# A change to a kernel

A Trainium2 kernel in raw Bass. Each change is traced through the code before it is run; then its result is given, and at the end why.

## The inputs

From the reference program:

~~~python
kernel_name = 'mk_seq_postln_d1_jaxref_r4_b7ea01'
_drawn_inputs = setup_inputs
def setup_inputs(seed: int=0):
    np.random.seed(seed)
    _w = jnp.asarray
    def _L0_attn_setup():
        import jax, jax.numpy as jnp
        import numpy as np
        key = jax.random.key(seed)
        k1, k2, k3 = jax.random.split(key, 3)
        B, S, D, N = (2, 512, 256, 16)
        H = D // N
        x = jax.random.normal(k1, (B, S, D), dtype=jnp.float32)
        W_qkv = jax.random.normal(k2, (N, D, 3 * H), dtype=jnp.float32) / np.sqrt(D).astype(np.float32)
        W_out = jax.random.normal(k3, (N, H, D), dtype=jnp.float32) / np.sqrt(D).astype(np.float32)
        return {'x': x, 'W_qkv': W_qkv, 'W_out': W_out}
    _L0_attn_in = _L0_attn_setup()
    def _L0_ffn_setup():
        import jax, jax.numpy as jnp
        import numpy as np
        B, S, D = (4, 512, 256)
        P = 9
        DM = D // 4
        EPS = 1e-05
        def _mix(x, mix_kernel):
            xp = jnp.pad(x, ((0, 0), (1, 1), (0, 0)))
            return mix_kernel[0] * xp[:, :-2] + mix_kernel[1] * xp[:, 1:-1] + mix_kernel[2] * xp[:, 2:]
        def _layernorm(h, gamma, beta):
            mu = jnp.mean(h, axis=-1, keepdims=True)
            var = jnp.var(h, axis=-1, keepdims=True)
            return (h - mu) * jax.lax.rsqrt(var + EPS) * gamma + beta
        key = jax.random.key(seed)
        ks = jax.random.split(key, 12)
        sc_in = 1.0 / np.sqrt(D)
        sc_mid = 1.0 / np.sqrt(DM)
        return {'x': jax.random.normal(ks[0], (B, S, D), dtype=jnp.float32), 'mix_kernel': jax.random.normal(ks[1], (3, D), dtype=jnp.float32) * 0.5, 'W1': jax.random.normal(ks[2], (P, D, DM), dtype=jnp.float32) * sc_in, 'b1': jnp.zeros((P, DM), dtype=jnp.float32), 'W2': jax.random.normal(ks[3], (P, DM, D), dtype=jnp.float32) * sc_mid, 'b2': jnp.zeros((P, D), dtype=jnp.float32), 'Wo1': jax.random.normal(ks[4], (D, DM), dtype=jnp.float32) * sc_in, 'bo1': jnp.zeros((DM,), dtype=jnp.float32), 'Wo2': jax.random.normal(ks[5], (DM, P), dtype=jnp.float32) * sc_mid, 'bo2': jnp.zeros((P,), dtype=jnp.float32), 'gamma': jnp.ones((D,), dtype=jnp.float32), 'beta': jnp.zeros((D,), dtype=jnp.float32)}
    _L0_ffn_in = _L0_ffn_setup()
    _d = {'L0_attn_x': _L0_attn_in['x'], 'L0_attn_W_qkv': _L0_attn_in['W_qkv'], 'L0_attn_W_out': _L0_attn_in['W_out'], 'L0_ffn_mix_kernel': _L0_ffn_in['mix_kernel'], 'L0_ffn_W1': _L0_ffn_in['W1'], 'L0_ffn_b1': _L0_ffn_in['b1'], 'L0_ffn_W2': _L0_ffn_in['W2'], 'L0_ffn_b2': _L0_ffn_in['b2'], 'L0_ffn_Wo1': _L0_ffn_in['Wo1'], 'L0_ffn_bo1': _L0_ffn_in['bo1'], 'L0_ffn_Wo2': _L0_ffn_in['Wo2'], 'L0_ffn_bo2': _L0_ffn_in['bo2'], 'L0_ffn_gamma': _L0_ffn_in['gamma'], 'L0_ffn_beta': _L0_ffn_in['beta']}
    _x0 = _d['L0_attn_x']
    _d['L0_attn_x'] = jax.random.normal(jax.random.fold_in(jax.random.key(seed), 1), (8, 1024, 256), dtype=_x0.dtype)
    del _x0
    return _d
def setup_inputs(seed=0):
    import zlib
    import numpy as np
    out = dict(_drawn_inputs(seed))
    spreads = {'L0_ffn_b1': (0.0, 0.1),
     'L0_ffn_b2': (0.0, 0.1),
     'L0_ffn_bo1': (0.0, 0.1),
     'L0_ffn_bo2': (0.0, 0.1),
     'L0_ffn_gamma': (1.0, 0.2),
     'L0_ffn_beta': (0.0, 0.1)}
    factors = {}
    for name, (base, spread) in spreads.items():
        noise = np.random.default_rng([zlib.crc32(name.encode()), seed]).standard_normal(out[name].shape)
        drawn = base * np.exp(spread * noise) if base else spread * noise
        out[name] = jnp.asarray(drawn.astype(out[name].dtype))
    for name, factor in factors.items():
        out[name] = (out[name] * factor).astype(out[name].dtype)
    return out
~~~

## The kernel

This version passes the check below. Parts that the changes do not touch are left out, as marked.

~~~python
from contextlib import ExitStack
import concourse.bass as bass
from concourse import mybir
ALU = mybir.AluOpType
ACT = mybir.ActivationFunctionType
AX_X = mybir.AxisListType.X
F32 = mybir.dt.float32
BF16 = mybir.dt.bfloat16
P = 128
BATCH, SEQ, D = 8, 1024, 256
HEADS, HD = 16, 16
KC = D // P
TILES = SEQ // P
CHUNK = 512
CHUNKS = SEQ // CHUNK
CT = CHUNK // P
QUAD = 4
QUADS = HEADS // QUAD
SLOTS = BATCH * QUADS
PARTS = 3
TERMS = [(0, 0), (0, 1), (0, 2), (1, 0), (1, 1), (2, 0)]
TROWS = len(TERMS) * HD
# ... lines 23 to 26 left out
VW = 28
# ... lines 28 to 30 left out
RUNS = 64
# ... lines 32 to 34 left out
PATHS, DM = 9, 64
WEIGHT_DMAS = 16 * (4 + 3 * KC + 2 * ((PATHS + 1) * DM // P - 1) + 5)
# ... lines 37 to 44 left out
RBANKS = 2
LOADS = 16 * (2 * len(TERMS) + 1)
AHEAD = 5
# ... lines 48 to 51 left out
    eng.affine_select(out=tile[:, :], in_=tile[:, :], compare_op=ALU.not_equal, fill=1.0,
                      base=0, pattern=[[-1, P]], channel_multiplier=1).then_inc(done, 1)
# ... lines 54 to 57 left out
def load_piece(sp, quads, qk_parts, v_rows, b, j, first, end):
    qs, ks, vq, loaded = quads
    for d in range(first, end):
        if d == 2 * len(TERMS):
            sp.dma_start(vblocks(vq)[:, j, :, :].rearrange("p t v -> p (t v)"), v_quads(v_rows, b)[j])\
                .then_inc(loaded[j], 16)
            return
        i = d // 2
        dst, r, part = ((qs, 0, TERMS[i][0]), (ks, HEADS * HD, TERMS[i][1]))[d % 2]
        r += j * QUAD * HD
        sp.dma_start(dst[i:TROWS:len(TERMS), j, :, :],
                     qk_parts[b, r:r + QUAD * HD, part, :].rearrange("(n h) s -> h n s", h=HD))\
            .then_inc(loaded[j], 16)
def load_quad(sp, quads, qk_parts, v_rows, b, j):
    load_piece(sp, quads, qk_parts, v_rows, b, j, 0, 2 * len(TERMS) + 1)
class Maxima:
    def __init__(self, nc, ctx, consts, quads):
        def sem(name):
            return ctx.enter_context(nc.semaphore(name))
        self.ident, self.ident16, self.mask16 = consts
        self.qs, self.ks = quads[0], quads[1]
# ... lines 79 to 109 left out
    def rows(self, pe, unit, j, i):
        heads, qt = UNITS[i]
        q = slice(qt * P, (qt + 1) * P)
        for mask, products in self.banks(unit, i):
            for k, (out, h, s) in enumerate(products):
                wide = out.shape[1]
# ... lines 116 to 127 left out
    def turn(self, pe, ps_x, e):
        pe.transpose(ps_x, self.mx[:, e, :, :].rearrange("p n t -> p (n t)"), self.ident[:, :])\
          .then_inc(self.max_t, 1)
# ... lines 131 to 143 left out
    def send(self, sp, t, j):
        sp.wait_ge(self.max_split, 4 * t + 4)
# ... lines 146 to 152 stand in the diff
        def pb(name, shape, dt):
            return ctx.enter_context(nc.psum_tensor(name, shape, dt))
        def sem(name):
# ... lines 156 to 161 stand in the diff
        wqk = sb("p_wqk", [P, KC, QKM, P], F32)
        x_rows = x_in[:, :, :].rearrange("p (c t) d -> p c t d", c=CHUNKS)
        x_t = sb("p_x_t", [P, CHUNKS, KC, CHUNK], F32)
        cuts = [0]
        for size in (CHUNKS * QKM * PARTS * CHUNK // 2, CHUNKS * QUADS * CT * QUAD * VW):
            cuts.append(cuts[-1] + size)
        parts, v_sb = (space[:, a:b] for a, b in zip(cuts, cuts[1:]))
        parts = parts.bitcast(BF16).rearrange("p (c m i q) -> p c m i q", c=CHUNKS, m=QKM, i=PARTS)
# ... lines 170 to 172 left out
        ps_qk = pb("p_ps_qk", [P, QKM, CHUNK], F32)
        ps_v = pb("p_ps_v", [P, 2, D], F32)
        ps_m = pb("p_ps_m", [P, RBANKS, CHUNK], F32)
        ps_x = ps_m[0:QUAD * TILES, 1, 0:P]
        def ahead(b, c, s):
# ... lines 178 to 184 stand in the diff
        x_loaded = [sem(f"p_x_loaded{c}") for c in range(CHUNKS)]
        xt_made = sem("p_xt_made")
# ... lines 187 to 189 left out
        hi_done = sem("p_hi_done")
        rest_done = sem("p_rest_done")
# ... lines 192 to 209 stand in the diff
                        sp.wait_ge(lo_done, u * QKM + m + 1)
                        sp.dma_start(qk_parts[b, m * P:(m + 1) * P, :, c * CHUNK:(c + 1) * CHUNK],
                                     parts[:, c, m, :, :]).then_inc(parts_stored[c], 16)
                    sp.wait_ge(v_kept, 2 * u + 2)
                    half = CT * QUAD * VW
                    sp.dma_start(v_quads(v_rows, b)[:, :, c * half:(c + 1) * half].rearrange("j p x -> p j x"),
                                 v_sb[:, c, :, :, :].rearrange("p j t v -> p j (t v)"))\
                        .then_inc(v_stored[c], 16)
                PLAN = {(2, 0): (0, 0, 3), (2, 1): (0, 3, 6), (3, 0): (0, 6, 9), (3, 1): (0, 9, 13),
                        (4, 0): (1, 0, 3), (4, 1): (1, 3, 6), (5, 0): (1, 6, 9), (5, 1): (1, 9, 13),
# ... lines 220 to 237 stand in the diff
                    sp.wait_ge(parts_stored[c], 16 * QKM)
# ... lines 239 to 259 stand in the diff
                        pool.wait_ge(parts_stored[c], 16 * QKM * b)
                        for m in range(QKM):
                            pool.wait_ge(mid_done, u * QKM + m + 1)
# ... lines 263 to 269 stand in the diff
                for c in range(CHUNKS):
                    dve.memset(v_sb[:, c, :, :, :].rearrange("p j t (n v) -> p (j t) n v", v=HD)
# ... lines 272 to 282 stand in the diff
                        def unit(s):
                            if ahead(b, c, s):
                                v, i = ahead(b, c, s)
                                maxima.take(dve, ps_m[:, :, :], v, v, i)
                                if v and i == TURN:
                                    maxima.split(dve, ps_x, 0)
                        def remain(m):
                            if not isinstance(u, int) or u:
                                dve.wait_ge(lo_done, (u - 1) * QKM + m + 1)
                            dve.wait_ge(hi_done, u * QKM + m + 1)
# ... lines 293 to 299 left out
                        unit(3)
                        unit(4)
                        unit(5)
                        remain(2)
# ... lines 304 to 309 stand in the diff
                for b in range(AHEAD, BATCH):
                    turn(b)
            @block.scalar
            def _(act):
# ... lines 314 to 319 stand in the diff
                def middle(u, c, m):
                    act.wait_ge(rest_done, u * QKM + m + 1)
                    act.activation(parts[:, c, m, 1, :], rest[:, m, :], ACT.Copy).then_inc(mid_done, 1)
                def keep_v(u, c, r):
                    act.wait_ge(v_made, 2 * u + r + 1)
                    for k in range(2):
                        kept = act.activation(
                            v_sb[:, c, :, 2 * r:2 * r + 2, (3 * k + 1) * HD:(3 * k + 3) * HD],
                            ps_v[:, :, :].rearrange("p t (j k v) -> p j t k v", j=QUADS, k=2)[:, :, :, k, :],
                            ACT.Copy)
                    kept.then_inc(v_kept, 1)
                def turn(b, last):
# ... lines 332 to 337 stand in the diff
                            middle(u - 1, 1 - c, QKM - 1)
                        act.wait_ge(parts_stored[c], 16 * QKM * b)
                        high(u, c, 0)
                        high(u, c, 1)
# ... lines 342 to 366 stand in the diff
                        pe.wait_ge(xt_kept, KC * (b * CHUNKS + c) + k)
                    for t in range(CT):
                        ins = pe.transpose(ps_t[:, t * P:(t + 1) * P],
                                           x_rows[:, c, t, k * P:(k + 1) * P], ident[:, :])
                    ins.then_inc(xt_made, 1)
# ... lines 372 to 377 stand in the diff
                        pe.wait_ge(loaded[1], LOADS)
                    if v and i == TURN:
                        maxima.turn(pe, ps_x, 0)
                    if v and i == TURN + 1:
                        pe.wait_ge(maxima.max_split, 2)
                    maxima.rows(pe, ps_m[:, :, :], v, i)
                def turn(b, end):
                    for c in range(CHUNKS):
                        u = b * CHUNKS + c
                        ahead_of = (b, c + 1) if c + 1 < CHUNKS else None if end else (b + 1, 0)
                        def unit(s):
                            if ahead(b, c, s):
                                rows(*ahead(b, c, s))
# ... lines 391 to 396 stand in the diff
                            last.then_inc(qk_made, 1)
                        def values(r):
                            if not isinstance(u, int) or u or r:
                                pe.wait_ge(v_kept, 2 * u + r)
                            for t in range(2):
                                for k in range(KC):
                                    s = (2 * r + t) * P
                                    last = pe.matmul(ps_v[:, t, :].rearrange("p (n h) -> p n h", h=HD),
# ... lines 405 to 410 stand in the diff
                        pe.wait_ge(xt_kept, KC * (u + 1))
                        product(0)
                        unit(1)
                        product(1)
# ... lines 415 to 429 stand in the diff
                with pe.Fori(1, AHEAD) as b:
                    turn(b, False)
                for b in range(AHEAD, BATCH):
                    turn(b, b == BATCH - 1)
class Residual:
    def __init__(self, nc, ctx, inputs, x, heads_out):
        def sb(name, shape):
            return ctx.enter_context(nc.sbuf_tensor(name, shape, F32))
        def sem(name):
            return ctx.enter_context(nc.semaphore(name))
        self.x_in, self.a_in, _ = inputs
# ... lines 441 to 445 left out
        self.wsum = sb("a_wsum", [P, HD])
        self.sums = sb("a_sums", [P, P])
        self.inv = sb("a_inv", [P, 2, P])
        self.inv_in = sb("a_inv_in", [P, HEADS, TILES, QI])
        self.in_loaded = sem("a_in_loaded")
        self.aw_sb = sb("a_aw_sb", [P, TILES, D])
# ... lines 452 to 528 left out
class Head:
    def __init__(self, nc, ctx):
        def sb(name, shape):
            return ctx.enter_context(nc.sbuf_tensor(name, shape, F32))
        def sem(name):
            return ctx.enter_context(nc.semaphore(name))
        sizes = [TILES * D, TILES * D, KC * (SEQ + 2), KC * SEQ, KC * SEQ]
        self.space = sb("h_space", [P, sum(sizes)])
# ... lines 537 to 550 left out
        self.const_made = sem("f_head_const")
# ... lines 552 to 556 left out
        self.xt_made = sem("f_xt_made")
# ... lines 558 to 564 left out
    def constants(self, pool):
        pool.memset(self.half[:, :], -0.5).then_inc(self.const_made, 1)
        for k in range(KC):
            pool.memset(self.x1_t[:, k, 0:SEQ + 2:SEQ + 1], 0.0).then_inc(self.const_made, 1)
# ... lines 569 to 574 left out
    def normalize(self, dve):
# ... lines 576 to 585 left out
        dve.tensor_scalar(self.ve_a[:, :], self.mv_a[:, :, 1], EPS, None, ALU.add).then_inc(self.ve_done, 1)
# ... lines 587 to 592 left out
    def transposes(self, pe, bank, g, k, ident):
# ... lines 594 to 596 left out
        ins.then_inc(self.xt_made, 1)
    def mix(self, dve, banks, mixk):
        for g in range(CHUNKS):
            for k in range(KC):
                dve.wait_ge(self.xt_made, KC * g + k + 1)
                dve.tensor_copy(self.x1_t[:, k, 1 + g * CHUNK:1 + (g + 1) * CHUNK], banks[KC * g + k])\
                   .then_inc(self.xt_kept, 1)
        for k in range(KC):
# ... lines 605 to 608 left out
            dve.scalar_tensor_tensor(out=self.mixa[:, k, :], in0=self.x1_t[:, k, 1:SEQ + 1],
                                     scalar=mixk[:, 1, k:k + 1], in1=self.mixa[:, k, :],
                                     op0=ALU.mult, op1=ALU.add).then_inc(self.chain, 1)
            dve.wait_ge(self.chain, 3 + k)
# ... lines 613 to 619 stand in the diff
        def pb(name, shape, dt):
            return ctx.enter_context(nc.psum_tensor(name, shape, dt))
        def sem(name):
# ... lines 623 to 629 stand in the diff
        COLS = [len(heads) * ((qt + 1) * P + P) for heads, qt in UNITS]
        WIDTHS = [160 + min(CHUNK, (c + 1) * CHUNK - kt * P) for c, kt in STEPS]
        ENDS = []
        for st in range(NST):
            due = sum(COLS) * sum(WIDTHS[:st + 1]) // sum(WIDTHS)
            ENDS.append(sum(sum(COLS[:i + 1]) <= due for i in range(NU)))
        SHARE = [range(a, b) for a, b in zip([0] + ENDS, ENDS)]
        PB = 3
# ... lines 638 to 645 stand in the diff
        ps_x = ps_m[0:QUAD * TILES, TURN % 2, 1, 0:P]
        scores = sem("a_scores")
        exps = [sem(f"a_exps{e}") for e in range(2)]
# ... lines 649 to 659 stand in the diff
            return [i for i, a in zip(share, at) if a == g]
        def step_shape(st):
# ... lines 662 to 664 left out
        with nc.Block() as block:
            @block.sync
            def _(sp):
                def turn(b, last):
                    for j in range(QUADS):
                        t = QUADS * b + j
                        later = not (isinstance(b, int) and b == 0)
                        if later or j:
                            before, jb = (b, j - 1) if j else (b - 1, QUADS - 1)
                            if not (last and j):
                                sp.wait_ge(pv_done, NST * t)
                                load_quad(sp, quads, qk_parts, v_rows, before + 1, jb)
                            residual.send_out(sp, before, jb)
                        if not (last and j == QUADS - 1):
                            maxima.send(sp, t + 1, (j + 1) % QUADS)
                        if later and j == 1:
                            residual.load_sums(sp, b - 1)
                            if not (isinstance(b, int) and b == 1):
                                residual.store_sum(sp, b - 2)
                            residual.load_inputs(sp, b - 1)
                            if last:
                                head.load(sp, residual)
# ... lines 687 to 692 stand in the diff
                    turn(b, False)
# ... lines 694 to 710 stand in the diff
                        for st, (c, kt) in enumerate(STEPS):
                            if kt < c * CT:
                                continue
                            pool.wait_ge(exps[1], 2 * (NST * t + st + 1))
                            pool.sem_inc(mask_turn, 1)
                            tile = probs[:, st % PB, :, 0:P]
                            pool.affine_select(out=tile, in_=tile, compare_op=ALU.is_ge, fill=0.0, base=0,
                                               pattern=[[0, QUAD], [1, P]], channel_multiplier=-1)\
                                .then_inc(masked, 1)
                            if st == CT - 1 and j == QUADS - 1 and not (isinstance(b, int) and b == 0):
                                residual.add_tiles(pool, b - 1, PIECE[0])
                            if st == CT - 1 and j == 0 and not (isinstance(b, int) and b < 2):
                                residual.add_tiles(pool, b - 2, PIECE[1])
                            if st == CT - 1 and j == QUADS - 2 and last:
                                head.scale(pool)
                turn(0, False)
                turn(1, False)
                with pool.Fori(2, BATCH - 1) as b:
# ... lines 729 to 731 left out
            def _(act):
                def keep_o(t, e, c, gone):
# ... lines 734 to 736 left out
                    runs = CHUNK // RUNS
# ... lines 738 to 744 left out
                def turn(b):
                    for j in range(QUADS):
                        t = QUADS * b + j
                        for st, (c, kt) in enumerate(STEPS):
                            off, width = step_shape(st)
                            if st >= PB or not (isinstance(t, int) and t == 0):
                                act.wait_ge(pv_done, NST * t + st - PB + 1)
                            for h in range(QUAD):
                                n = QUAD * st + h
                                act.wait_ge(scores, QUAD * NST * t + n + 1)
                                act.activation(probs[:, st % PB, h, 0:width], ps_s[:, n % BANKS, 0:width],
                                               ACT.Exp, scale=SCALE).then_inc(exps[h % 2], 1)
                            if st == 0 and not (isinstance(t, int) and t == 0):
# ... lines 758 to 766 stand in the diff
                keep_o(SLOTS - 1, (QUADS - 1) % 2, 1, sent_before(BATCH - 1, QUADS - 1))
            @block.vector
            def _(dve):
                def turn(b, last):
                    for j in range(QUADS):
                        t = QUADS * b + j
                        more = not (last and j + 2 >= QUADS)
                        after = not (last and j == QUADS - 1)
                        later = not (isinstance(b, int) and b == 0)
                        for st in range(NST):
                            if more:
                                for i in SHARE[st]:
                                    maxima.take(dve, ps_m[:, i % 2, :, :], t + 2, j % 2, i)
                                    if i == TURN:
                                        maxima.split(dve, ps_x, t + 1)
                            elif after and st == 0:
                                maxima.split(dve, ps_x, t + 1)
# ... lines 784 to 792 stand in the diff
                head.normalize(dve)
                head.mix(dve, [ps_m[:, i // RBANKS, i % RBANKS, :] for i in range(CHUNKS * KC)], mixk)
            @block.tensor
            def _(pe):
                def rows(v, j, i):
                    pe.wait_ge(maxima.rows_max, NU * v + i - 1)
                    if i == TURN + 2:
                        pe.wait_ge(maxima.max_split, 4 * v - 2)
# ... lines 801 to 813 stand in the diff
                    pe.wait_ge(exps[1], 2 * (NST * t + st + 1))
                    if kt >= c * CT:
# ... lines 816 to 824 left out
                def turn(b, last):
                    for j in range(QUADS):
# ... lines 827 to 831 left out
                        pe.wait_ge(maxima.max_sent, 16 * PARTS * (t + 1))
                        if more:
                            pe.wait_ge(loaded[jm], LOADS * (b + 1 + (j + 2) // QUADS))
                        for st, (c, kt) in enumerate(STEPS):
# ... lines 836 to 847 left out
                            if st == 1 and after and not more:
                                pe.wait_ge(maxima.rows_max, NU * SLOTS)
# ... lines 850 to 864 left out
def feed_stage(nc, residual, head, weights, w_loaded, out):
    with ExitStack() as ctx:
        def sb(name, shape, dt):
            return ctx.enter_context(nc.sbuf_tensor(name, shape, dt))
        def pb(name, shape, dt):
            return ctx.enter_context(nc.psum_tensor(name, shape, dt))
        def sem(name):
            return ctx.enter_context(nc.semaphore(name))
        w1_sb, w2_sb, wo2_sb, bias, mixk, row = weights
        PATHS, DM = w1_sb.shape[2] - 1, w1_sb.shape[3]
# ... lines 875 to 877 left out
        ones = sb("f_ones", [P, P], F32)
# ... lines 879 to 909 left out
        ps_o = pb("f_ps_o", [P, 2, 2, D], F32)
# ... lines 911 to 913 left out
        const_done = sem("f_const_done")
# ... lines 915 to 924 left out
        xt_made = head.xt_made
# ... lines 926 to 942 left out
        stored = sem("f_stored")
# ... lines 944 to 963 left out
                def turn(b, e, last):
                    if not isinstance(b, int) or b + 2 < BATCH:
                        sp.wait_ge(x1_done, CHUNKS * (b + 1))
                        load_aw(b + 2, e)
                    if not (isinstance(b, int) and b == 0):
                        for c in range(CHUNKS):
                            store(b - 1, c)
# ... lines 971 to 1019 left out
                def turn(b, e, last):
                    first = isinstance(b, int) and b == 0
                    for c in range(CHUNKS):
                        n = CHUNKS * b + c
                        if not first:
                            finish(norms(b, c, last))
                        if c == 0 and not last:
                            scale_a(1 if first else norms(b, c, last) + 2)
                        if c:
                            add_beta(n - 1, e, 0)
                        elif not first:
                            add_beta(n - 1, 1 - e, 1)
# ... lines 1032 to 1315 left out
    HANDED.update(x=x, w_qkv=w_qkv)
# ... lines 1317 to 1320 left out
    HANDED.update(qk_parts=qk_parts, v_rows=v_rows, load_weights=load_weights)
def feed(nc, division, inputs, load_in, weights, w_loaded, out):
    w1_sb, w2_sb, wo2_sb, bias, mixk, wout_sb, row = weights
    x, w_qkv, qk_parts, v_rows, load_weights = \
        (HANDED[k] for k in ("x", "w_qkv", "qk_parts", "v_rows", "load_weights"))
    with ExitStack() as ctx:
        residual = Residual(nc, ctx, inputs, x, division.heads_out)
        head = Head(nc, ctx)
        with ExitStack() as inner:
            def sb(name, shape, dt):
                return inner.enter_context(nc.sbuf_tensor(name, shape, dt))
# ... lines 1332 to 1334 left out
            qs = sb("s_qs", [P, QUADS, QUAD, SEQ], BF16)
            ks = sb("s_ks", [P, QUADS, QUAD, SEQ], BF16)
# ... lines 1337 to 1345 stand in the diff
        'L0_ffn_gamma', 'L0_ffn_beta']
def layer(nc, x, w_qkv, w_out, mix_kernel, w1, b1, w2, b2, wo1, bo1, wo2, bo2, gamma, beta, out):
    qk_parts = nc.dram_tensor("qk_parts", (BATCH, 2 * HEADS * HD, PARTS, SEQ), BF16).ap()
    v_rows = nc.dram_tensor("v_rows", (BATCH, TILES, P, HEADS * VW), F32).ap()
    inv_rows = nc.dram_tensor("inv_rows", (QUAD, SEQ), F32).ap()
    heads_out = nc.dram_tensor("heads_out", (BATCH, SEQ, D), F32).ap()
    PATHS, _, DM = w1.shape
# ... lines 1353 to 1355 left out
    with ExitStack() as ctx:
        def sb(name, shape, dt, stack=ctx):
            return stack.enter_context(nc.sbuf_tensor(name, shape, dt))
# ... lines 1359 to 1362 left out
        mixk = sb("f_mixk", [P, 3, KC], F32)
        wout_sb = sb("f_wout", [P, HEADS * HD // P, D], F32)
        row = sb("f_row", [1, 2 * D + PATHS], F32)
        x_in = sb("f_x_in", [P, TILES, D], F32)
        a_in = sb("f_a_in", [P, TILES, D], F32)
        w_loaded = ctx.enter_context(nc.semaphore("f_w_loaded"))
        in_loaded = ctx.enter_context(nc.semaphore("f_in_loaded"))
        def load_in(sp, b):
            sp.dma_start(x_in[:, :, :], x[b].rearrange("(t p) d -> p t d", p=P)).then_inc(in_loaded, 16)
            sp.dma_start(a_in[:, :, :], heads_out[b].rearrange("(t p) d -> p t d", p=P)).then_inc(in_loaded, 16)
        def load_weights(sp):
            sp.dma_start(wout_sb[:, :, :], w_out.rearrange("(a n) h d -> (n h) a d", n=P // HD))\
                .then_inc(w_loaded, 16)
            for i, v in enumerate((gamma, beta)):
                sp.dma_start(row[:, i * D:(i + 1) * D], v.rearrange("(a d) -> a d", a=1)).then_inc(w_loaded, 16)
            sp.dma_start(row[:, 2 * D:2 * D + PATHS], bo2.rearrange("(a d) -> a d", a=1)).then_inc(w_loaded, 16)
            for k in range(KC):
                rows = slice(k * P, (k + 1) * P)
                sp.dma_start(w1_sb[:, k, 0:PATHS, :], w1[:, rows, :].rearrange("p d m -> d p m"))\
                    .then_inc(w_loaded, 16)
                sp.dma_start(w1_sb[:, k, PATHS, :], wo1[rows, :]).then_inc(w_loaded, 16)
                sp.dma_start(mixk[:, :, k], mix_kernel[:, rows].rearrange("t d -> d t"),
                             allow_slow_non_contiguous=True).then_inc(w_loaded, 16)
            for m in range(LAST):
                sp.dma_start(w2_sb[:, m, :], w2[2 * m:2 * m + 2].rearrange("q m d -> (q m) d"))\
                    .then_inc(w_loaded, 16)
                sp.dma_start(bias[:, m:m + 1],
                             b1[2 * m:2 * m + 2].rearrange("q (m o) -> (q m) o", o=1)).then_inc(w_loaded, 16)
            sp.dma_start(w2_sb[0:DM, LAST, :], w2[PATHS - 1]).then_inc(w_loaded, 16)
            sp.dma_start(w2_sb[DM:X2, LAST, :], b2).then_inc(w_loaded, 16)
# ... lines 1393 to 1396 left out
        with ExitStack() as inner:
# ... lines 1398 to 1401 left out
            ks = sb("a_ks", [P, QUADS, QUAD, SEQ], BF16, inner)
            vq = sb("a_vq", [P, QUADS, TILES, QUAD, VW], F32, inner)
            loaded = [inner.enter_context(nc.semaphore(f"a_loaded{j}")) for j in range(QUADS)]
# ... lines 1405 to 1423 left out
~~~

## The check

Each version is built for the chip and then run in the instruction-level simulator with its race detector on. The run must end, and the outputs must be finite and agree with the reference within bounds. A version can fail by a data race, a semaphore race, a deadlock, NaN or inf, wrong values, a read of memory that it has not written, or a refusal by the build. The simulator fills memory that was never written with NaN and refuses most reads of bytes that still belong to an earlier tile. The race detector takes semaphore waits and drains, with what follows from them, as order. Queue order serves between TensorE's matmuls and transposes, except in the row-tile case below; on another engine it does not order a compute instruction's write after an earlier compute instruction's read, whatever the distance. It also counts as data races, when nothing orders them, two engines on one PSUM bank and 32-partition quadrant, reads included; two matmuls from different row tiles of one tiling mode into one bank and quadrant; and two Pool instructions in which different Q7 cores both read or both write the same 16 partitions, the cores being counted from each operand's start partition. A wait on an engine's compute instruction covers its earlier compute instructions. Most reads of SBUF or PSUM bytes last written under another tensor's name are refused, padding included.

## Change 1, to the kernel above

~~~diff
--- before.py
+++ after.py
@@ -146,7 +146,8 @@
         for i in range(PARTS):
             sp.dma_start(self.qs[TROWS + i:TROWS + i + 1, j, :, :].rearrange("o n (t q) -> o (n t) q", q=P),
                          self.mrow[:, i, :]).then_inc(self.max_sent, 16)
-def project_stage(nc, x, w_qkv, qk_parts, v_rows, maxima, load_weights, x_in, space, consts, quads):
+def project_stage(nc, x, w_qkv, qk_parts, v_rows, residual, maxima, weights, stored, head, x_in,
+                  consts, quads):
     with ExitStack() as ctx:
         def sb(name, shape, dt):
             return ctx.enter_context(nc.sbuf_tensor(name, shape, dt))
@@ -156,6 +157,11 @@
             return ctx.enter_context(nc.semaphore(name))
         ident, ident16, mask16 = consts
         ks, vq, loaded = quads[1:]
+        wout, load_weights, weights_loaded = weights
+        parts_stored, v_stored = stored
+        space = head.space
+        ones = residual.aw_sb[:, 0, 0:P]
+        wide = residual.inv_in[:, :, 0, :]
         QKM = 2 * HEADS * HD // P
         HPC = P // HD
         w = sb("p_w", [P, KC, HEADS, 3 * HD], F32)
@@ -178,7 +184,7 @@
             k = (CHUNKS * (b - AHEAD) + c) * STEPS_IN + s if isinstance(b, int) else -1
             return divmod(k, NU) if 0 <= k < 2 * NU else None
         w_loaded = sem("p_w_loaded")
-        w_packed = sem("p_w_packed")
+        w_packed = [sem(f"p_w_packed{c}") for c in range(KC)]
         ident_done = sem("p_ident_done")
         const_done = sem("p_const_done")
         ones_done = sem("p_ones_done")
@@ -192,18 +198,20 @@
         mid_done = sem("p_mid_done")
         lo_done = sem("p_lo_done")
         v_kept = sem("p_v_kept")
-        parts_stored = [sem(f"p_parts_stored{c}") for c in range(CHUNKS)]
-        v_stored = [sem(f"p_v_stored{c}") for c in range(CHUNKS)]
+        sum_ones = sem("p_sum_ones")
+        wsum_made = sem("p_wsum_made")
+        wsum_kept = sem("p_wsum_kept")
+        wsum_cut = sem("p_wsum_cut")
+        def pack(copy, qk, c):
+            return copy(wqk[:, c, qk * QKM // 2:(qk + 1) * QKM // 2, :].rearrange("p m (n h) -> p (m n) h", h=HD),
+                        w[:, c, :, qk * HD:(qk + 1) * HD])
+        def load_x(eng, b, c):
+            eng.dma_start(x_rows[:, c, :, :],
+                          x[b].rearrange("(t p) d -> p t d", p=P)[:, c * CT:(c + 1) * CT, :])\
+               .then_inc(x_loaded[c], 16)
         with nc.Block() as block:
             @block.sync
             def _(sp):
-                for c in range(KC):
-                    sp.dma_start(w[:, c, :, :], w_qkv[:, c * P:(c + 1) * P, :].rearrange("n p e -> p n e"))\
-                        .then_inc(w_loaded, 16)
-                def load_x(b, c):
-                    sp.dma_start(x_rows[:, c, :, :],
-                                 x[b].rearrange("(t p) d -> p t d", p=P)[:, c * CT:(c + 1) * CT, :])\
-                        .then_inc(x_loaded[c], 16)
                 def store(b, c):
                     u = b * CHUNKS + c
                     for m in range(QKM):
@@ -220,18 +228,19 @@
                         (6, 1): (2, 0, 4), (7, 0): (2, 4, 8), (7, 1): (2, 8, 13)}
                 def turn(b, last):
                     for c in range(CHUNKS):
-                        if not last:
-                            sp.wait_ge(xt_made, 2 * (b * CHUNKS + c) + 2)
-                            load_x(b + 1, c)
+                        if (b, c) == (BATCH - 1, CHUNKS - 1):
+                            load_piece(sp, quads, qk_parts, v_rows, 0, *PLAN[b, c])
                         store(b, c)
-                        if (b, c) in PLAN:
+                        if (b, c) in PLAN and (b, c) != (BATCH - 1, CHUNKS - 1):
                             load_piece(sp, quads, qk_parts, v_rows, 0, *PLAN[b, c])
-                        if (b, c) == (6, 0):
-                            load_weights(sp)
                         if (b, c) == (6, 1):
                             maxima.send(sp, 0, 0)
-                for c in range(CHUNKS):
-                    load_x(0, c)
+                load_x(sp, 0, 0)
+                for c in range(KC):
+                    sp.dma_start(w[:, c, :, :], w_qkv[:, c * P:(c + 1) * P, :].rearrange("n p e -> p n e"))\
+                        .then_inc(w_loaded, 16)
+                load_x(sp, 0, 1)
+                load_weights(sp)
                 turn(0, False)
                 turn(1, False)
                 for c in range(CHUNKS):
@@ -239,21 +248,26 @@
                     sp.wait_ge(v_stored[c], 16)
                 for b in range(2, BATCH):
                     turn(b, b == BATCH - 1)
-                for c in range(CHUNKS):
-                    sp.wait_ge(parts_stored[c], 16 * QKM * BATCH)
-                    sp.wait_ge(v_stored[c], 16 * BATCH)
             @block.gpsimd
             def _(pool):
                 identity(pool, ident, ident_done)
                 pool.memset(mask16[:, :, :], 0.0).then_inc(const_done, 1)
-                for j in range(QUADS):
-                    pool.wait_ge(const_done, 1 + j)
-                    pool.memset(ks[TROWS:P, j, :, :], 1.0).then_inc(const_done, 1)
-                pool.wait_ge(const_done, 1 + QUADS)
+                pool.wait_ge(const_done, 1)
                 pool.affine_select(out=mask16[:, :, :], in_=mask16[:, :, :], compare_op=ALU.is_ge, fill=NEG,
                                    base=0, pattern=[[0, QUAD], [-1, P]], channel_multiplier=1).then_inc(const_done, 1)
                 pool.wait_ge(ident_done, 2)
                 pool.tensor_copy(ident16[:, :], ident[:, :]).then_inc(const_done, 1)
+                pool.memset(ones, 1.0).then_inc(sum_ones, 1)
+                def cut():
+                    runs = P // HEADS
+                    pool.wait_ge(wsum_kept, 1)
+                    pool.affine_select(out=wide, in_=wide, compare_op=ALU.is_ge, fill=0.0,
+                                       base=0, pattern=[[-runs, HEADS], [0, HD]], channel_multiplier=1)\
+                        .then_inc(wsum_cut, 1)
+                    pool.wait_ge(wsum_cut, 1)
+                    pool.affine_select(out=wide, in_=wide, compare_op=ALU.is_ge, fill=0.0,
+                                       base=runs - 1, pattern=[[runs, HEADS], [0, HD]], channel_multiplier=-1)\
+                        .then_inc(wsum_cut, 1)
                 def turn(b):
                     for c in range(CHUNKS):
                         u = b * CHUNKS + c
@@ -263,7 +277,10 @@
                             pool.tensor_tensor(parts[:, c, m, 2, :], rest[:, m, :], parts[:, c, m, 1, :],
                                                ALU.subtract).then_inc(lo_done, 1)
                 turn(0)
-                with pool.Fori(1, BATCH) as b:
+                with pool.Fori(1, AHEAD) as b:
+                    turn(b)
+                cut()
+                for b in range(AHEAD, BATCH):
                     turn(b)
             @block.vector
             def _(dve):
@@ -272,11 +289,7 @@
                                [:, :, 0:VBLOCKS:3, :], 1.0).then_inc(ones_done, 1)
                 dve.wait_ge(w_loaded, 16 * KC)
                 for qk in range(2):
-                    for c in range(KC):
-                        dve.tensor_copy(
-                            wqk[:, c, qk * QKM // 2:(qk + 1) * QKM // 2, :]
-                            .rearrange("p m (n h) -> p (m n) h", h=HD),
-                            w[:, c, :, qk * HD:(qk + 1) * HD]).then_inc(w_packed, 1)
+                    pack(dve.tensor_copy, qk, 0).then_inc(w_packed[0], 1)
                 def turn(b):
                     for c in range(CHUNKS):
                         u = b * CHUNKS + c
@@ -304,6 +317,12 @@
                         unit(6)
                         unit(7)
                         remain(3)
+                        if isinstance(b, int) and b == 0:
+                            for j in range(2 * c, 2 * c + 2):
+                                dve.memset(ks[TROWS:P, j, :, :], 1.0)
+                        if isinstance(b, int) and (b, c) == (AHEAD, 0):
+                            dve.wait_ge(wsum_cut, 2)
+                            dve.tensor_reduce(residual.wsum[:, :], wide.rearrange("p n i -> p i n"), AX_X, ALU.add)
                 turn(0)
                 with dve.Fori(1, AHEAD) as b:
                     turn(b)
@@ -314,6 +333,8 @@
                 def keep_x(b, c, k):
                     act.wait_ge(xt_made, KC * (b * CHUNKS + c) + k + 1)
                     act.activation(x_t[:, c, k, :], ps_t[:, :], ACT.Copy).then_inc(xt_kept, 1)
+                    if k == KC - 1 and not (isinstance(b, int) and b == BATCH - 1):
+                        load_x(act, b + 1, c)
                 def high(u, c, m):
                     act.wait_ge(qk_made, u * QKM + m + 1)
                     act.activation(parts[:, c, m, 0, :], ps_qk[:, m, :], ACT.Copy).then_inc(hi_done, 1)
@@ -332,6 +353,10 @@
                     for c in range(CHUNKS):
                         u = b * CHUNKS + c
                         ahead_of = (b, c + 1) if c + 1 < CHUNKS else None if last else (b + 1, 0)
+                        if isinstance(b, int) and (b, c) == (AHEAD, 0):
+                            act.wait_ge(wsum_made, 1)
+                            act.activation(wide, ps_m[:, 0, 0:D].rearrange("p (n i) -> p n i", i=HD), ACT.Copy)\
+                               .then_inc(wsum_kept, 1)
                         if ahead_of:
                             keep_x(*ahead_of, 0)
                         if not isinstance(u, int) or u:
@@ -342,25 +367,37 @@
                         middle(u, c, 0)
                         if ahead_of:
                             keep_x(*ahead_of, 1)
+                        else:
+                            high(u, c, 2)
                         middle(u, c, 1)
-                        act.wait_ge(v_stored[c], 16 * b)
-                        keep_v(u, c, 0)
-                        high(u, c, 2)
-                        keep_v(u, c, 1)
-                        middle(u, c, 2)
-                        high(u, c, 3)
+                        if ahead_of:
+                            act.wait_ge(v_stored[c], 16 * b)
+                            keep_v(u, c, 0)
+                            high(u, c, 2)
+                            keep_v(u, c, 1)
+                            middle(u, c, 2)
+                            high(u, c, 3)
+                        else:
+                            high(u, c, 3)
+                            middle(u, c, 2)
+                            act.wait_ge(v_stored[c], 16 * b)
+                            keep_v(u, c, 0)
+                            middle(u, c, 3)
+                            keep_v(u, c, 1)
                 for k in range(KC):
                     keep_x(0, 0, k)
+                act.wait_ge(w_loaded, 16 * KC)
+                for qk in range(2):
+                    pack(lambda to, of: act.activation(to, of, ACT.Copy), qk, 1).then_inc(w_packed[1], 1)
                 act.wait_ge(ones_done, CHUNKS)
                 turn(0, False)
-                with act.Fori(1, BATCH - 1) as b:
+                with act.Fori(1, AHEAD) as b:
                     turn(b, False)
-                turn(BATCH - 1, True)
-                middle(BATCH * CHUNKS - 1, CHUNKS - 1, QKM - 1)
+                for b in range(AHEAD, BATCH):
+                    turn(b, b == BATCH - 1)
             @block.tensor
             def _(pe):
                 pe.wait_ge(ident_done, 2)
-                pe.wait_ge(w_packed, 2 * KC)
                 def transposes(b, c, k):
                     pe.wait_ge(x_loaded[c], 16 * b + 16)
                     if not isinstance(b, int) or b or c or k:
@@ -372,6 +409,7 @@
                 def rows(v, i):
                     if not v and not i:
                         pe.wait_ge(loaded[0], LOADS)
+                        pe.wait_ge(wsum_kept, 1)
                     else:
                         pe.wait_ge(maxima.rows_max, NU * v + i)
                     if v and i == 0:
@@ -391,6 +429,9 @@
                         def product(m):
                             if not isinstance(u, int) or u:
                                 pe.wait_ge(rest_done, (u - 1) * QKM + m + 1)
+                            elif m % (QKM // 2) == 0:
+                                for k in range(KC):
+                                    pe.wait_ge(w_packed[k], 1 + m // (QKM // 2))
                             for k in range(KC):
                                 last = pe.matmul(ps_qk[:, m, :], wqk[:, k, m, :], x_t[:, c, k, :],
                                                  start=(k == 0), stop=(k == KC - 1))
@@ -405,6 +446,8 @@
                                                      x_t[:, c, k, s:s + P], w[:, k, :, 2 * HD:3 * HD],
                                                      start=(k == 0), stop=(k == KC - 1))
                             last.then_inc(v_made, 1)
+                        if isinstance(b, int) and (b, c) == (AHEAD, 0):
+                            output_sums()
                         if ahead_of:
                             transposes(*ahead_of, 0)
                         unit(0)
@@ -415,15 +458,28 @@
                         unit(2)
                         if ahead_of:
                             transposes(*ahead_of, 1)
-                        unit(3)
-                        values(0)
-                        unit(4)
-                        product(2)
-                        unit(5)
-                        values(1)
-                        unit(6)
-                        product(3)
-                        unit(7)
+                            unit(3)
+                            values(0)
+                            unit(4)
+                            product(2)
+                            unit(5)
+                            values(1)
+                            unit(6)
+                            product(3)
+                            unit(7)
+                        else:
+                            unit(3)
+                            product(2)
+                            product(3)
+                            values(0)
+                            values(1)
+                def output_sums():
+                    pe.wait_ge(weights_loaded, WEIGHT_DMAS)
+                    pe.wait_ge(sum_ones, 1)
+                    WC = HEADS * HD // P
+                    for a in range(WC):
+                        last_mm = pe.matmul(ps_m[:, 0, 0:D], ones, wout[:, a, :], start=(a == 0), stop=(a == WC - 1))
+                    last_mm.then_inc(wsum_made, 1)
                 for k in range(KC):
                     transposes(0, 0, k)
                 turn(0, False)
@@ -613,7 +669,7 @@
             dve.scalar_tensor_tensor(out=self.xm[:, k, :], in0=self.x1_t[:, k, 2:SEQ + 2],
                                      scalar=mixk[:, 2, k:k + 1], in1=self.mixa[:, k, :],
                                      op0=ALU.mult, op1=ALU.add).then_inc(self.xm_done, 1)
-def attend_stage(nc, qk_parts, v_rows, residual, maxima, head, mixk, weights, consts, quads):
+def attend_stage(nc, qk_parts, v_rows, residual, maxima, head, mixk, stored, consts, quads):
     with ExitStack() as ctx:
         def sb(name, shape, dt):
             return ctx.enter_context(nc.sbuf_tensor(name, shape, dt))
@@ -623,7 +679,6 @@
             return ctx.enter_context(nc.semaphore(name))
         ident, ident16, mask16 = consts
         qs, ks, vq, loaded = quads
-        wout, w_loaded = weights
         o_sb, o_kept, out_sent = residual.o_sb, residual.o_kept, residual.out_sent
         STEPS = [(c, kt) for c in range(CHUNKS) for kt in range(CT * (c + 1))]
         NST = len(STEPS)
@@ -638,8 +693,6 @@
         BANKS = 3
         assert NU % 2 == 0 and QUAD * NST % BANKS == 0
         probs = sb("a_probs", [P, PB, QUAD, CHUNK], F32)
-        ones = residual.aw_sb[:, 0, 0:P]
-        wide = residual.inv_in[:, :, 0, :]
         ps_s = pb("a_ps_s", [P, BANKS, CHUNK], F32)
         ps_m = pb("a_ps_m", [P, 2, RBANKS, CHUNK], F32)
         ps_o = pb("a_ps_o", [P, CHUNK], F32)
@@ -649,11 +702,6 @@
         mask_turn = sem("a_mask_turn")
         masked = sem("a_masked")
         pv_done = sem("a_pv_done")
-        sum_ones = sem("a_sum_ones")
-        wsum_made = sem("a_wsum_made")
-        wsum_kept = sem("a_wsum_kept")
-        wsum_cut = sem("a_wsum_cut")
-        wsum_done = sem("a_wsum_done")
         def part(share, g):
             n = len(share)
             at = sorted(([2, 4, 2, 4, 1, 4] + n * [4])[:n])
@@ -687,6 +735,9 @@
                         if later and j == 2:
                             residual.spread_inv(sp, b - 1)
                 load_quad(sp, quads, qk_parts, v_rows, 0, QUADS - 1)
+                for c in range(CHUNKS):
+                    sp.wait_ge(stored[0][c], 16 * BATCH * 2 * HEADS * HD // P)
+                    sp.wait_ge(stored[1][c], 16 * BATCH)
                 turn(0, False)
                 turn(1, False)
                 with sp.Fori(2, BATCH - 1) as b:
@@ -694,17 +745,7 @@
                 turn(BATCH - 1, True)
             @block.gpsimd
             def _(pool):
-                pool.memset(ones, 1.0).then_inc(sum_ones, 1)
                 head.constants(pool)
-                runs = P // HEADS
-                pool.wait_ge(wsum_kept, 1)
-                pool.affine_select(out=wide, in_=wide, compare_op=ALU.is_ge, fill=0.0,
-                                   base=0, pattern=[[-runs, HEADS], [0, HD]], channel_multiplier=1)\
-                    .then_inc(wsum_cut, 1)
-                pool.wait_ge(wsum_cut, 1)
-                pool.affine_select(out=wide, in_=wide, compare_op=ALU.is_ge, fill=0.0,
-                                   base=runs - 1, pattern=[[runs, HEADS], [0, HD]], channel_multiplier=-1)\
-                    .then_inc(wsum_cut, 1)
                 def turn(b, last):
                     for j in range(QUADS):
                         t = QUADS * b + j
@@ -758,9 +799,6 @@
                                 keep_o(t - 1, (j - 1) % 2, 1, sent_before(*((b, j - 1) if j else (b - 1, QUADS - 1))))
                             if st == CT:
                                 keep_o(t, j % 2, 0, sent_before(b, j))
-                act.wait_ge(wsum_made, 1)
-                act.activation(wide, ps_o[:, 0:D].rearrange("p (n i) -> p n i", i=HD), ACT.Copy)\
-                   .then_inc(wsum_kept, 1)
                 turn(0)
                 with act.Fori(1, BATCH) as b:
                     turn(b)
@@ -784,9 +822,6 @@
                             if later and j == 2 and st == 0:
                                 residual.invert(dve, b - 1)
                 turn(0, False)
-                dve.wait_ge(wsum_cut, 2)
-                dve.tensor_reduce(residual.wsum[:, :], wide.rearrange("p n i -> p i n"), AX_X, ALU.add)\
-                   .then_inc(wsum_done, 1)
                 with dve.Fori(1, BATCH - 1) as b:
                     turn(b, False)
                 turn(BATCH - 1, True)
@@ -801,13 +836,6 @@
                     if i == TURN:
                         maxima.turn(pe, ps_x, (j + 1) % 2)
                     maxima.rows(pe, ps_m[:, i % 2, :, :], j, i)
-                pe.wait_ge(w_loaded, WEIGHT_DMAS)
-                pe.wait_ge(sum_ones, 1)
-                WC = HEADS * HD // P
-                for a in range(WC):
-                    last_mm = pe.matmul(ps_o[:, 0:D], ones, wout[:, a, :], start=(a == 0), stop=(a == WC - 1))
-                last_mm.then_inc(wsum_made, 1)
-                pe.wait_ge(wsum_kept, 1)
                 def products(t, j, st):
                     c, kt = STEPS[st]
                     off, width = step_shape(st)
@@ -1337,9 +1365,12 @@
             vq = sb("s_vq", [P, QUADS, TILES, QUAD, VW], F32)
             loaded = [inner.enter_context(nc.semaphore(f"s_loaded{j}")) for j in range(QUADS)]
             consts, quads = (ident, ident16, mask16), (qs, ks, vq, loaded)
+            stored = [[inner.enter_context(nc.semaphore(f"s_{n}_stored{c}")) for c in range(CHUNKS)]
+                      for n in ("parts", "v")]
             maxima = Maxima(nc, inner, consts, quads)
-            project_stage(nc, x, w_qkv, qk_parts, v_rows, maxima, load_weights, inputs[0], head.space, consts, quads)
-            attend_stage(nc, qk_parts, v_rows, residual, maxima, head, mixk, (wout_sb, w_loaded), consts, quads)
+            project_stage(nc, x, w_qkv, qk_parts, v_rows, residual, maxima,
+                          (wout_sb, load_weights, w_loaded), stored, head, inputs[0], consts, quads)
+            attend_stage(nc, qk_parts, v_rows, residual, maxima, head, mixk, stored, consts, quads)
         feed_stage(nc, residual, head, (w1_sb, w2_sb, wo2_sb, bias, mixk, row), w_loaded, out)
 _INS = ['L0_attn_x', 'L0_attn_W_qkv', 'L0_attn_W_out', 'L0_ffn_mix_kernel', 'L0_ffn_W1', 'L0_ffn_b1',
         'L0_ffn_W2', 'L0_ffn_b2', 'L0_ffn_Wo1', 'L0_ffn_bo1', 'L0_ffn_Wo2', 'L0_ffn_bo2',
~~~

### Trace

1. The hunks, in order.
 - Signature of `project_stage`: it now takes `residual`, `weights`, `stored` and `head`. `ones` and `wide` become views of `residual.aw_sb` and `residual.inv_in`, and `space = head.space`.
 - Semaphores: `w_packed` is split in two; `parts_stored` and `v_stored` come from outside; the `wsum` semaphores move in.
 - SP: `load_x` mostly leaves for ACT, `load_weights` goes to the start, the last `load_piece` precedes the last `store`, and the closing waits on stores are removed.
 - Pool: the `ks` memsets are removed, a `ones` memset and `cut()` are added, and the loop is split at `AHEAD`.
 - DVE: packs only k=0, memsets `ks[TROWS:P]`, reduces `wide`.
 - ACT: issues `load_x`, copies `wide` out of `ps_m`, packs k=1, reorders the last chunk.
 - PE: per-half waits on `w_packed`, `output_sums` into `ps_m[:, 0, 0:D]`, reordered last chunk.
 - `attend_stage`: the sums are removed. SP waits on `stored` after `load_quad`. Pool now starts with `head.constants(pool)`.

2. Can `load_x` on ACT overwrite `x_rows` too early? `keep_x(b, c, k)` first waits `xt_made` for KC*(2b+c)+k+1, and the load is issued only at k=1. For (0,0) that is 2, after both groups of transposes have read `x_rows[:, 0]`. The load of batch 1 raises `x_loaded[0]` from 16 to 32, and PE waits for 16*1+16 = 32. For b=7 the guard stops it. One load per chunk semaphore is outstanding at a time, so no intermediate count is ambiguous.

3. Weight packing. DVE writes `wqk[:, 0]` and ACT writes `wqk[:, 1]`, both after `w_loaded` reaches 32. PE at u=0 waits for 1 on both before m=0 and for 2 on both before m=2. ACT reaches its packs after `keep_x(0, 0, k)`, which needs only the transposes; PE's next dependence on it comes later. `values` reads `w` after the waits for 1. No cycle appears.

4. `output_sums` at (5,0). PE waits `weights_loaded` at 16*(4+6+8+5) = 368, met by the DMAs issued at the start, and `sum_ones` at 1. It writes bank 0 of `ps_m`. ACT waits `wsum_made`, copies, and raises `wsum_kept`. Would unit 0 overwrite the bank during that read? `rows(0, 0)` has `pe.wait_ge(wsum_kept, 1)`, so no. Turns 0 to 4 give `ahead` a negative k or a register, hence no earlier use.

5. Does `cut()` deadlock? Pool's u=9, m=3 needs `mid_done` from ACT's `middle(u - 1, 1 - c, QKM - 1)`, which in program order follows ACT's `wide` copy at (5,0). PE gets to (5,0) needing only `rest_done` of u=8 and `v_kept` of u=9. Thus `wsum_made`, `wsum_kept`, then Pool's last m=3, then `cut()`, then DVE's wait for `wsum_cut` at 2 after `remain(3)` of u=10. That chain runs forward. The second select waits on the first by `pool.wait_ge(wsum_cut, 1)`.

6. `ks[96:128]` memsets on DVE carry no increment. DMA pieces write rows `i:TROWS`, below 96, so they are disjoint. Later DVE `rest_done` increments, which PE waits for, cover them before (5,0).

7. The last chunk, u=15. PE order: unit(3), product 2, product 3, values 0, values 1. ACT order: high 0, 1, middle 0, high 2, middle 1, high 3, middle 2, keep_v 0, middle 3, keep_v 1. `values(1)` needs `v_kept` 31 from keep_v 0, which needs `v_made` 31 from values 0. DVE still calls units 4 to 7 where PE does not: is there a unit there? With two banks of 512 columns, the eight query tiles of four heads would give 1+1+2+2+4*4 = 22 units, and 2*22 = 44; with eight steps per chunk, (7,1) step 4 is k = 44, just outside. `UNITS` and `STEPS_IN` are left out, so this is plausible but not proven.

8. The removed SP waits. Before, SP ended the project block with `sp.wait_ge(parts_stored[c], 16 * QKM * BATCH)` and the `v_stored` twin, so every store had finished reading `parts` and `v_sb` before the next block. Now the final stores of b=7 may be in flight at the block's end. ACT's and Pool's waits reach only 16*QKM*7, which covers b=0 to 6. The replacement stands in attend's SP stream, ahead of SP's own turns; it protects later DRAM loads on SP. What else touches the source bytes?

9. Sources: `parts` and `v_sb` lie in `head.space`, words 0 to 6144 and 6144 to 9728 (2*4*3*256 = 6144; 2*4*4*4*28 = 3584). `Head` cuts the same space as `[TILES * D, TILES * D, KC * (SEQ + 2), ...]`. The piece of KC*(SEQ+2) fits only `x1_t`, which is indexed to SEQ+2; taken in order it starts at word 4096 and ends at 6148. The cutting lines are left out, but the size names the piece.

10. `head.constants(pool)` does `pool.memset(self.x1_t[:, k, 0:SEQ + 2:SEQ + 1], 0.0)`: words 4096 and 5121 for k=0, 5122 and 6147 for k=1. In `parts`, chunk 1 starts at 3072 and each m takes 768 words: word 4096 is in m=1 (3840 to 4608), words 5121 and 5122 in m=2 (4608 to 5376). Word 6147 is in `v_sb` chunk 0. All are sources of batch 7's stores.

11. Is there a wait between? In attend, Pool's first instruction is now `head.constants(pool)`; the printed memsets have no wait in front. The SP waits on `stored` give no signal to Pool before it. The block boundary can line up engines, but a DMA's landing is known only by its full completion semaphore, as the Trainium skill's DMA page states, and nobody waited for it. The Trainium skill does not say that a block's end waits for DMAs; the old explicit waits did that work. So Pool's write and the DMA's read of the same `h_space` bytes are unordered.

12. Other uses of freed memory: the `p_` tensors have no store reading them, and the `s_` quads outlive both stages. `wide` and `ones` are read within the project stage, and later writes follow the block boundary. `wsum_done` is gone, but the reduce lies a whole block before its readers.

13. Weighing: the earlier places close, apart from the left-out unit count. The certain gap is batch 7's `parts` stores being read by DMA while Pool zeroes the edges of `x1_t`. A detector that works by semaphore order should report it at the start of the attend block, whatever the timing. The forecast is a data race; the remaining doubt is the unseen cut of `head.space` and what the block's end orders.

Verdict before the run: it fails with a data race (chance of passing: 14 in 100).

### Result

The version failed with a data race.

~~~text
RaceCondition: Single-core race (core 0)
WRITE(h_space) without proper synchronization with prior op READ(h_space) that updates s_parts_stored1 to 480, but this WRITE only waited on s_parts_stored1 >= 448. The prior op is SDMA packets on HWDGE queue of SP (qSPDynamicHW) engines 0,1,2,3,4,5,6,7,8,9,10,11,12,13,14,15 (#145 on engine 0).
Prior Instruction I-279 :  SP DMACopy wait:S[p_lo_done]>=62 out=[dt.bfloat16@qk_parts_set+11403776:[[1024, 384], [1, 1], [1, 512]]] in=[dt.bfloat16@h_space_set+7680:[[20488, 128], [512, 3], [1, 512]]] queue=qSPDynamicHW mode=Copy oob_is_err=True cce_op=AluOpType.bypass single_packet=False ant_dge_precooked=False  update:S[s_parts_stored1]+=16
Current Instruction I-2473 :  PL Memset out=[dt.float32@h_space_set+4096:[[10244, 128], [1025, 2]]] mode=Const constant=0  update:S[f_head_const]++1
~~~

## Trying a fix

Steps 8 to 11 hold: the Memset is step 10's k=0 clear at `h_space` word 4096; the DMA is batch 7's m=1 store, raising `s_parts_stored1` to 480, while 448 was waited. Let Pool wait for both final counts, since word 6147 also lies in `v_sb`.

~~~diff
--- before.py
+++ after.py
@@ -746,4 +746,7 @@
             @block.gpsimd
             def _(pool):
+                for c in range(CHUNKS):
+                    pool.wait_ge(stored[0][c], 16 * BATCH * 2 * HEADS * HD // P)
+                    pool.wait_ge(stored[1][c], 16 * BATCH)
                 head.constants(pool)
                 def turn(b, last):
~~~

Pool now waits for 512 on each parts semaphore and 128 on each v semaphore, the totals of all eight batches, before its first write to `h_space` in the attend block. All those stores are issued in the previous block, so no cycle arises. SP already waits for the same totals before later loads into this space. The remaining risk is a fault hidden behind this one, likely in the moved sums or the reordered last chunk. Chance of passing: 86 in 100.

The patched version passed the check.

The pass confirms that the added waits remove the reported race; the patched version was not run on a chip. The patch cures the fault. Of the printed `x1_t` words, 4096, 5121 and 5122 lie in chunk 1's parts and 6147 in chunk 0's values, so the other two waits are wider than those writes need. Pool's start loses its overlap with the last stores. SP's closing waits, put back, would be another place.

## Why change 1 failed

The deciding rule is the Trainium skill's DMA page: only the full completion count shows that a DMA has finished. SP's closing waits in the project block drained every store before the change; moved into attend's SP stream, they order only SP's later work and what waits on it. A chip is exposed too, since nothing orders the memset after the DMA's read and a late store could send zeros to `qk_parts`; not run.

The trace in hindsight. The forecast was right, by the right cause: steps 8 to 11 reach it.

Step 5 is false in "needing only `rest_done` of u=8 and `v_kept` of u=9": at u=9 PE also waits for `xt_kept` up to 21 and `x_loaded[0]` at 96. The forward chain stands.

Step 9 inferred the left-out cut of `head.space`; the memset at 4096, step 1025, in rows of 10244 confirms the `x1_t` start. Step 13's doubt about what the block's end orders is settled: the detector took no order from it for the DMA. Step 7's unit count rested on left-out lines; the patched version leaves those loops untouched and ends.

To carry over. When waits for DMA completion move from the end of one block into one engine's stream in the next, check every other engine's accesses there that nothing orders after those waits: writes against the DMA's source bytes, reads and writes against its destination bytes, including views that share a buffer under another name.
